# Attention value splitting into three bf16 parts: new storage layout, ACT/DVE division of labour, and a new DVE schedule for value parts and head sums

A Trainium2 kernel in raw Bass, reviewed for correctness before it was run.

## The reference

~~~python
import numpy as np
import jax
import jax.numpy as jnp
def _softmax(x, axis=-1):
    return jax.nn.softmax(x, axis=axis)
def _gelu(x):
    return jax.nn.gelu(x, approximate=True)
def _silu(x):
    return jax.nn.silu(x)
def _sigmoid(x):
    return jax.nn.sigmoid(x)
def _layernorm(x, axis=-1, eps=1e-5):
    m = jnp.mean(x, axis=axis, keepdims=True)
    v = jnp.var(x, axis=axis, keepdims=True)
    return (x - m) / jnp.sqrt(v + eps)
def _scatter_add(tgt, idx, src, axis=0):
    return tgt.at[idx].add(src)
def _segment_sum(src, seg, n):
    return jax.ops.segment_sum(src, seg, n)
kernel_name = 'mk_adj_resnorm_d2_adj_512_10e2f9'
def setup_inputs(seed: int = 0):
    np.random.seed(seed)
    _w = jnp.asarray
    def _rec_inputs():
        import jax
        import jax.numpy as jnp
        _gk = jax.random.key(seed)
        x = -0.0005207 + 1.001 * jax.random.normal(jax.random.fold_in(_gk, 1), (16, 1024, 512), jnp.float32)
        _w = (1.0 + jnp.arange(1024, dtype=jnp.float32)) ** -0.5
        _w = _w / _w.mean()
        _pij = jnp.clip(0.015625 * _w[:, None] * _w[None, :], 0.0, 1.0)
        _a = jax.random.uniform(jax.random.fold_in(_gk, 2), (16, 1024, 1024)) < _pij
        _a = jnp.logical_or(_a, jnp.eye(1024, dtype=bool))
        _af = _a.astype(jnp.float32)
        adj = _af
        return x, adj
    x, adj = _rec_inputs()
    def _L0_gnn_setup():
        import jax, jax.numpy as jnp
        import numpy as np
        N = 4096
        F_IN = 512
        UNITS = 64
        HEADS = 8
        NEG_BIG = -10000000000.0
        key = jax.random.key(seed)
        ks = jax.random.split(key, 7)
        X = jax.random.normal(ks[0], (1, N, F_IN), dtype=jnp.float32)
        A = (jax.random.uniform(ks[1], (1, N, N)) < 0.008).astype(jnp.float32)
        A = jnp.maximum(A, jnp.eye(N, dtype=jnp.float32)[None])
        glorot = lambda k, shp: jax.random.uniform(k, shp, jnp.float32, -1.0, 1.0) * jnp.sqrt(6.0 / (shp[-2] + shp[-1]))
        W = glorot(ks[2], (HEADS, F_IN, UNITS))
        b = jnp.zeros((HEADS, UNITS), dtype=jnp.float32)
        a_self = glorot(ks[3], (HEADS, UNITS, 1))[..., 0]
        a_neigh = glorot(ks[4], (HEADS, UNITS, 1))[..., 0]
        return {'X': X, 'A': A, 'W': W, 'b': b, 'a_self': a_self, 'a_neigh': a_neigh}
    _L0_gnn_all = _L0_gnn_setup()
    _L0_gnn_in = {k: v for k, v in _L0_gnn_all.items() if k in ('W', 'b', 'a_self', 'a_neigh', )}
    del _L0_gnn_all
    def _L1_gnn_setup():
        import jax, jax.numpy as jnp
        import numpy as np
        EPS = 1e-06
        key = jax.random.key(seed)
        k1, k2, k3 = jax.random.split(key, 3)
        B, N, F, O = (8, 4096, 512, 512)
        x = jax.random.normal(k1, (B, N, F), dtype=jnp.float32)
        adj = jax.random.uniform(k2, (B, N, N), dtype=jnp.float32)
        W = jax.random.normal(k3, (O, 2 * F), dtype=jnp.float32) * (1.0 / np.sqrt(2 * F))
        return {'x': x, 'adj': adj, 'W': W}
    _L1_gnn_all = _L1_gnn_setup()
    _L1_gnn_in = {k: v for k, v in _L1_gnn_all.items() if k in ('W', )}
    del _L1_gnn_all
    return {
        "x": x,
        "adj": adj,
        "L0_gnn_W": _L0_gnn_in["W"],
        "L0_gnn_b": _L0_gnn_in["b"],
        "L0_gnn_a_self": _L0_gnn_in["a_self"],
        "L0_gnn_a_neigh": _L0_gnn_in["a_neigh"],
        "L1_gnn_W": _L1_gnn_in["W"],
    }
def reference(x, adj, L0_gnn_W, L0_gnn_b, L0_gnn_a_self, L0_gnn_a_neigh, L1_gnn_W):
    import jax
    import jax.numpy as jnp
    def _L0_gnn_ref(X, A, W, b, a_self, a_neigh):
        import jax, jax.numpy as jnp
        import numpy as np
        N = 4096
        F_IN = 512
        UNITS = 64
        HEADS = 8
        NEG_BIG = -10000000000.0
        feats = jnp.einsum('bnf,hfu->bhnu', X, W)
        e_self = jnp.einsum('bhnu,hu->bhn', feats, a_self)
        e_neigh = jnp.einsum('bhnu,hu->bhn', feats, a_neigh)
        dense = e_self[..., :, None] + e_neigh[..., None, :]
        dense = jax.nn.leaky_relu(dense, negative_slope=0.2)
        dense = dense + NEG_BIG * (1.0 - A[:, None, :, :])
        att = jax.nn.softmax(dense, axis=-1)
        out = jnp.einsum('bhij,bhju->bhiu', att, feats) + b[None, :, None, :]
        out = out.transpose(0, 2, 1, 3).reshape(X.shape[0], X.shape[1], HEADS * UNITS)
        return jax.nn.relu(out)
    def _L1_gnn_ref(x, adj, W):
        import jax, jax.numpy as jnp
        import numpy as np
        EPS = 1e-06
        deg = jnp.sum(adj, axis=-1, keepdims=True)
        agg = jnp.einsum('bij,bjf->bif', adj, x) / jnp.maximum(deg, EPS)
        cat = jnp.concatenate([x, agg], axis=2)
        out = jnp.einsum('bnf,of->bno', cat, W)
        return jax.nn.relu(out)
    x = _layernorm(x + _L0_gnn_ref(x, adj, L0_gnn_W, L0_gnn_b, L0_gnn_a_self, L0_gnn_a_neigh), axis=-1)
    x = _layernorm(x + _L1_gnn_ref(x, adj, L1_gnn_W), axis=-1)
    return x
_drawn_inputs = setup_inputs
def setup_inputs(seed=0):
    import zlib
    import numpy as np
    out = dict(_drawn_inputs(seed))
    spreads = {'L0_gnn_b': (0.0, 0.1)}
    factors = {}
    for name, (base, spread) in spreads.items():
        noise = np.random.default_rng([zlib.crc32(name.encode()), seed]).standard_normal(out[name].shape)
        drawn = base * np.exp(spread * noise) if base else spread * noise
        out[name] = jnp.asarray(drawn.astype(out[name].dtype))
    for name, factor in factors.items():
        out[name] = (out[name] * factor).astype(out[name].dtype)
    return out
~~~

## The kernel before

This version passed the check below.

Parts that the change does not touch are left out, as marked.

~~~python
from contextlib import ExitStack
import concourse.bass as bass
from concourse import mybir
F32 = mybir.dt.float32
F32R = mybir.dt.float32r
BF16 = mybir.dt.bfloat16
F16 = mybir.dt.float16
F8 = mybir.dt.float8e4
U16 = mybir.dt.uint16
ALU = mybir.AluOpType
ACT = mybir.ActivationFunctionType
AX = mybir.AxisListType
P = 128
LN_EPS = 1e-5
DEG_EPS = 1e-6
SLOPE = 0.2
STEP = 2.0 ** 100
X1_SCALE = 2.0 ** 11
MASK_SLOTS = 8
STEP_SLOTS = 4
PARTS = 3
EDGE = 0x00C0
UPPER_UNIT = 2.0 ** -9
LOWER_UNIT = -2.0
class Signal:
    def __init__(self, sem, per_batch):
        self.sem, self.per_batch = sem, per_batch
    def at(self, batch, count):
        assert 0 < count <= self.per_batch
        return batch * self.per_batch + count
def gat_sage_kernel(nc, x, adj, gat_w, gat_b, gat_self, gat_neigh, sage_w, out):
    B, N, D = x.shape
    H, _, U = gat_w.shape
    T = N // P
    KC = D // P
    HALF = T // 2
    U1 = U + 1
    HU = H * U
    SC = 2 * H
    BANK = 512
    TPB = BANK // P
    QPB = 3
    GROUPS = (T + QPB - 1) // QPB
    AGG_BANKS = ((0, 1, 2, 6), (7, 3, 0, 1))
    O1_BANKS = (4, 6)
    EARLY = 4
    ADJ_BANKS = (3, 7)
    ADJ_SLOTS = 3
    XT_BANKS = (6, 7, 6, 7, 0, 1, 0, 1)
    FT_BANKS = (0, 1, 4, 5, 4, 5, 4, 5)
    TURN_AT = (10, 13, 18, 21)
    FIRST, SECOND = slice(0, HALF), slice(HALF, T)
    CHAIN = 4 + 4 * T
    with ExitStack() as ctx:
        def sb(name, shape, dt):
            return ctx.enter_context(nc.sbuf_tensor(name, shape, dt))
        def sem(name):
            return ctx.enter_context(nc.semaphore(name))
# ... lines 59 to 61 left out
        ones16 = sb("ones16", [SC, P], F32)
        bias_bc = sb("bias_bc", [P, HU], F32)
        w0h = sb("w0h", [P, KC, HU], F32R)
        w0l = sb("w0l", [P, KC, HU], F32R)
        wah_wide = sb("wah_wide", [P, (KC - 1) * SC + P], F32R)
        wal_wide = sb("wal_wide", [P, (KC - 1) * SC + P], F32R)
        wah, wal = (w[:, 0:KC * SC].rearrange("p (c n) -> p c n", c=KC) for w in (wah_wide, wal_wide))
        w1h = sb("w1h", [P, 2 * KC, D], F32R)
        w1l = sb("w1l", [P, 2 * KC, D], F32R)
        xs = sb("xs", [P, T, D], F32)
        x1_parts = sb("x1_parts", [P, 2, T, D], F16)
        x1h, x1l = x1_parts[:, 0], x1_parts[:, 1]
        pool32 = x1_parts[:, :, :, :].rearrange("p k t d -> p (k t d)").bitcast(F32)
        HEAD = 2 * T * U1
        HALF_HEAD = T * U1
        def head_of(words):
            return words.rearrange("p (k t u) -> p k t u", k=2, t=T)
        val32 = [head_of(pool32[:, 0:HEAD]), head_of(pool32[:, T * D - HEAD:T * D])]
        lower = pool32[:, HEAD:HEAD + HALF_HEAD].rearrange("p (t u) -> p t u", u=U1)
        feat = sb("feat", [P, T, H, U1], F32)
        trh = sb("trh", [P, KC, HALF * P], F32R)
        trl = sb("trl", [P, KC, HALF * P], F32R)
        adj_nat = sb("adj_nat", [P, ADJ_SLOTS, N], F32)
        lead_x = adj_nat[:, 0:2].rearrange("p s (k d) -> p (s k) d", k=2)
        adj_halves = [adj_nat[:, s].bitcast(BF16).rearrange("p (n z) -> p n z", z=2)[:, :, 1] for s in range(ADJ_SLOTS)]
        adj_t = sb("adj_t", [P, T, N], U16)
        def low_bytes(words):
            return words.bitcast(F8).rearrange("p (n k) -> p k n", k=2)[:, 0]
        def high_bytes(words):
            return words.bitcast(F8).rearrange("p (n k) -> p k n", k=2)[:, 1]
        sc_row = sb("sc_row", [SC, N], F32)
        s_bc = sb("s_bc", [P, 2, N], F32)
        x1t_h = sb("x1t_h", [P, KC, P], F32R)
        x1t_l = sb("x1t_l", [P, KC, P], F32R)
        step = sb("step", [P, STEP_SLOTS, N], U16)
        tail_x = step[:, :, :].rearrange("p s n -> p (s n)").bitcast(F32).rearrange("p (t d) -> p t d", t=HALF)
        mask = sb("mask", [P, MASK_SLOTS, N], U16)
        rest32 = [head_of(sb(f"rest32_{i}", [P, HEAD], F32)[:]) for i in range(2)]
        third = sb("third", [P, 2, 2, T, U1], BF16)
        def upper_half(words):
            return words.bitcast(BF16).rearrange("p k t (u z) -> p k t u z", z=2)[:, :, :, :, 1]
        val = [(upper_half(val32[i]), upper_half(rest32[i]), third[:, i]) for i in range(2)]
        sc_nat = sb("sc_nat", [P, T, SC], F32)
        nmax16 = sb("nmax16", [SC, 2], F32)
        diag_first = sb("diag_first", [SC, SC], F32)
        diag16 = sb("diag16", [SC, SC], F32)
        nmax = sb("nmax", [P, SC], F32)
        n_step = sb("n_step", [P, T, H], F32)
        dn = sb("dn", [P, T, H], F32)
        ts = sb("ts", [P, T, H], F32)
        ts_hi = sb("ts_hi", [P, T, H], F32)
        key_w = sb("key_w", [P, 2, T, H], F32)
        qry_exp = sb("qry_exp", [P, T, H], F32)
        qry_w = sb("qry_w", [P, T, H], F32)
# ... lines 116 to 130 left out
        y_out = mask32[:, 2 * D:4 * D].rearrange("p (s d) -> p s d", s=2)
        w_raw = feat[:, 0:4, :, :].rearrange("p a b c -> p (a b c)")[:, 0:KC * HU].rearrange(
            "p (c n) -> p c n", c=KC)
        a_bc = z
# ... lines 135 to 137 left out
        six = ctx.enter_context(nc.psum_tensor("six", [P, 6 * BANK], F32))
        bank = [six[:, k * BANK:(k + 1) * BANK] for k in range(6)]
        pair = ctx.enter_context(nc.psum_tensor("pair", [P, 2 * BANK], F32))
# ... lines 141 to 150 left out
        def signal(name, per_batch):
            return Signal(sem(name), per_batch)
        xt_ps = signal("xt_ps", T)
        xt_hi = signal("xt_hi", T)
# ... lines 155 to 157 left out
        ft_ps = signal("ft_ps", T)
        ft_sb = signal("ft_sb", T)
        sc_ps = signal("sc_ps", 2)
        sc_f32 = signal("sc_f32", 2)
# ... lines 162 to 166 left out
        max_ps = signal("max_ps", 1)
        weights_in = signal("weights_in", 3)
        weights = signal("weights", 3)
        qry_ok = signal("qry_ok", 1)
        ones_ok = signal("ones_ok", 1)
        chain = signal("chain", CHAIN)
        s_stored = signal("s_stored", 2 * 16)
        s_in = [signal(f"s_in{i}", 16 * H // 2) for i in range(2)]
        stepped = signal("stepped", H * T)
        masked = signal("masked", H * T)
        mask_used = signal("mask_used", H * (T - 1))
        val_f32 = signal("val_f32", H + 1)
        val_rest = signal("val_rest", H + 1)
        val_p2 = signal("val_p2", H + 1)
        sums_ps = signal("sums_ps", H * GROUPS)
        lower_ok = signal("lower_ok", H * GROUPS)
        head_ok = signal("head_ok", H * GROUPS)
        deg_ps = signal("deg_ps", 1)
        deg_max = signal("deg_max", 1)
        rdeg_ok = signal("rdeg_ok", 1)
        rden_ok = signal("rden_ok", 2)
        ln0_norm = signal("ln0_norm", T)
        ln0_sum = signal("ln0_sum", T)
        ln0_mv = signal("ln0_mv", T)
        ln0_sd = signal("ln0_sd", T)
# ... lines 192 to 209 left out
        def rows(v):
            return v.rearrange("h u -> (h u)").partition_broadcast(P)
        s_dram = nc.dram_tensor("self_scores", [H, N], F32, kind="Internal").ap()
        def col(c):
            return slice(c * P, (c + 1) * P)
        N_CONST = 8
        turnstile = sem("turnstile")
# ... lines 217 to 309 left out
        def _(pool):
            pool.memset(ident[:], 0.0).then_inc(pool_const, 1)
            pool.wait_ge(pool_const, 1)
            pool.affine_select(out=ident[:], in_=ident[:], compare_op=ALU.not_equal, fill=1.0, base=0,
                               pattern=[[-1, P]], channel_multiplier=1).then_inc(consts, 1)
            pool.wait_ge(consts, 1)
            pool.tensor_copy(ident_bf[:], ident[:]).then_inc(consts, 1)
            pool.memset(ones16[:], 1.0).then_inc(consts, 1)
            pool.memset(ones_bf[:], 1.0).then_inc(consts, 1)
            pool.memset(eps[:, 0:1], LN_EPS / X1_SCALE ** 2).then_inc(consts, 1)
            pool.memset(eps[:, 1:2], LN_EPS * X1_SCALE ** 2).then_inc(consts, 1)
            pool.memset(wah_wide[:].bitcast(F32), 0.0).then_inc(consts, 1)
            pool.memset(wal_wide[:].bitcast(F32), 0.0).then_inc(consts, 1)
            with pool.Fori(0, B) as b:
                def norm(t):
                    if t >= 2:
                        pool.wait_ge(ln0_sum.sem, ln0_sum.at(b, t - 1))
                    pool.tensor_tensor(z[:, t % 2].rearrange("p (h u) -> p h u", h=H), feat[:, t, :, 0:U],
                                       rden[:, t, :].unsqueeze(2).broadcast_to([P, H, U]),
                                       ALU.mult).then_inc(ln0_norm.sem, 1)
                def x1_low(t):
                    pool.wait_ge(x1_ok.sem, x1_ok.at(b, t + 1))
                    pool.tensor_tensor(x1l[:, t, :], xs[:, t, :], x1h[:, t, :], ALU.subtract).then_inc(x1_lo.sem, 1)
                pool.wait_ge(rden_ok.sem, rden_ok.at(b, 1))
                pool.wait_ge(ln0_norm.sem, ln0_norm.at(b, 1))
                norm(1)
                norm(2)
                for t in range(T):
                    x1_low(t)
                    if t == 0:
                        pool.wait_ge(rden_ok.sem, rden_ok.at(b, 2))
                    if t + 3 < T:
                        norm(t + 3)
        @block.scalar
        def _(act):
            def copy(o, i, scale=1.0):
                return act.activation(o, i, ACT.Copy, scale=scale)
            for c in range(2 * KC):
                act.wait_ge(w1_ps, c + 1)
                copy(w1h[:, c, :], bank[c % 2][:]).then_inc(w1_hi, 1)
            def x_high(b, t):
                act.wait_ge(xt_ps.sem, xt_ps.at(b, t + 1))
                copy(trh[:, :, col(t % HALF)],
                     bank[XT_BANKS[t]][:].rearrange("p (k n) -> p k n", k=KC)).then_inc(xt_hi.sem, 1)
            def score_rows(b, i):
                act.wait_ge(sc_ps.sem, sc_ps.at(b, i + 1))
                half = slice(i * HALF * P, (i + 1) * HALF * P)
                copy(sc_row[:, half], bank[6][0:SC, :]).then_inc(sc_f32.sem, 1)
            def batch(b, more):
                def make_step(g):
                    h, jt = divmod(g, T)
                    if g >= STEP_SLOTS:
                        act.wait_ge(masked.sem, masked.at(b, g - STEP_SLOTS + 1))
                    if jt == 0:
                        loaded = s_in[h % 2]
                        act.wait_ge(loaded.sem, loaded.at(b, 16 * (h // 2 + 1)))
                        stand(act)
                    act.activation(step[:, g % STEP_SLOTS], s_bc[:, h % 2], ACT.Sigmoid, scale=STEP,
                                   bias=n_step[:, jt, h:h + 1]).then_inc(stepped.sem, 1)
                def weight_exp(o, a, k):
                    act.wait_ge(weights_in.sem, weights_in.at(b, 3))
                    act.activation(o, a[:], ACT.Exp, scale=k).then_inc(weights.sem, 1)
                score_rows(b, 1)
                weight_exp(key_w[:, 0], dn, 1.0)
                weight_exp(key_w[:, 1], dn, SLOPE)
                weight_exp(qry_exp[:], ts_hi, SLOPE - 1.0)
                for g in range(H * T):
                    make_step(g)
                    if more and g - 9 in TURN_AT:
                        if g - 9 == TURN_AT[0]:
                            act.wait_ge(ft_ps.sem, ft_ps.at(b, T))
                        x_high(b + 1, TURN_AT.index(g - 9))
                def x1_parts_of(t):
                    act.wait_ge(ln0_nb.sem, ln0_nb.at(b, t + 1))
                    act.activation(x1h[:, t, :], xs[:, t, :], ACT.Identity, bias=nb[:, t:t + 1],
                                   scale=rs[:, t:t + 1]).then_inc(x1_hi.sem, 1)
                    act.wait_ge(x1_hi.sem, x1_hi.at(b, t + 1))
                    act.activation(xs[:, t, :], xs[:, t, :], ACT.Identity, bias=nb[:, t:t + 1],
                                   scale=rs[:, t:t + 1]).then_inc(x1_ok.sem, 1)
                def x1t_high(t):
                    act.wait_ge(x1t_ps.sem, x1t_ps.at(b, t + 1))
                    if t >= 1:
                        act.wait_ge(o1_ps.sem, o1_ps.at(b, t))
                    copy(x1t_h[:], bank[5][:].rearrange("p (k n) -> p k n", k=KC)).then_inc(x1t_hi.sem, 1)
                for t in range(T):
                    act.wait_ge(ln0_mv.sem, ln0_mv.at(b, t + 1))
                    act.activation(sd[:, t:t + 1], mv[:, t, 1:2], ACT.Sqrt, bias=eps[:, 0:1],
                                   scale=1.0 / X1_SCALE ** 2).then_inc(ln0_sd.sem, 1)
                    x1_parts_of(t)
                    if more and t == 1:
                        score_rows(b + 1, 0)
                    if t == 5:
                        x1t_high(0)
                def agg_high(half):
                    for f in range(KC):
                        act.wait_ge(agg_ps.sem, agg_ps.at(b, half * KC + f + 1))
                        copy(trh[:, f, :], bank[AGG_BANKS[half][f]][:]).then_inc(aggt_hi.sem, 1)
                def by_degree(t):
                    if t == 0:
                        act.wait_ge(rdeg_ok.sem, rdeg_ok.at(b, 1))
                    act.wait_ge(o2_ps.sem, o2_ps.at(b, t + 1))
                    if t >= 2:
                        act.wait_ge(o_sum.sem, o_sum.at(b, t - 1))
                    copy(o2s[:, t % 2], bank[2][:], rdeg[:, t:t + 1]).then_inc(o2_sb.sem, 1)
                def ln1_root(t):
                    act.wait_ge(ln1_mv.sem, ln1_mv.at(b, t + 1))
                    act.activation(sd1[:, t % 2:t % 2 + 1], mv1[:, t % 2, 1:2], ACT.Sqrt,
                                   bias=eps[:, 1:2]).then_inc(ln1_sd.sem, 1)
                agg_high(0)
                x1t_high(1)
                for t in range(T):
                    if more and t >= HALF + 1:
                        act.wait_ge(o2_ps.sem, o2_ps.at(b, t))
                        x_high(b + 1, t - 1)
                    if more and t == T - 1:
                        act.wait_ge(o2_ps.sem, o2_ps.at(b, T))
                        x_high(b + 1, T - 1)
                    by_degree(t)
# ... lines 428 to 436 left out
            score_rows(0, 0)
            act.wait_ge(ft_ps.sem, ft_ps.at(0, HALF))
            for t in range(HALF, T):
                x_high(0, t)
            with act.Fori(0, B - 1) as b:
                batch(b, True)
            batch(B - 1, False)
        @block.vector
        def _(dve):
            dve.wait_ge(w_in[0], 16 * KC)
            dve.tensor_copy(w0h[:], w_raw).then_inc(w_ready, 1)
            dve.wait_ge(w_ready, 1)
            dve.tensor_tensor(w0l[:], w_raw, w0h[:].bitcast(F32), ALU.subtract).then_inc(w_ready, 1)
            dve.wait_ge(w_in[1], 32)
            dve.wait_ge(consts, N_CONST)
# ... lines 452 to 456 left out
                    dve.tensor_reduce(wa32[:, c, k * H:(k + 1) * H], prod[:, 0].rearrange("p (h u) -> p h u", h=H),
                                      AX.X, ALU.add).then_inc(wa_step, 1)
                    dve.wait_ge(wa_step, n + 2)
                    n += 2
            dve.tensor_copy(wah, wa32[:]).then_inc(w_ready, 1)
            dve.wait_ge(w_ready, 3)
            dve.tensor_tensor(wal, wa32[:], wah.bitcast(F32),
                              ALU.subtract).then_inc(w_ready, 1)
            for c in range(2 * KC):
                dve.wait_ge(w1_hi, c + 1)
                dve.tensor_tensor(w1l[:, c, :], bank[c % 2][:], w1h[:, c, :].bitcast(F32),
                                  ALU.subtract).then_inc(w1_lo, 1)
            def value_parts(b, h, tiles=slice(0, T)):
                count = 1 if tiles.stop == HALF else h + 2
                n = tiles.stop - tiles.start
                first, second, last = (part[:, :, tiles] for part in val[h % 2])
                whole, rest = val32[h % 2][:, :, tiles], rest32[h % 2][:, :, tiles]
                if h >= 2:
                    dve.wait_ge(sums_ps.sem, sums_ps.at(b, (h - 1) * GROUPS))
                dve.tensor_tensor(whole, feat[:, tiles, h, :].unsqueeze(1).broadcast_to([P, 2, n, U1]),
                                  key_w[:, :, tiles, h:h + 1].to_broadcast([P, 2, n, U1]),
                                  ALU.mult).then_inc(val_f32.sem, 1)
                dve.wait_ge(val_f32.sem, val_f32.at(b, count))
                dve.tensor_tensor(rest, whole, first, ALU.subtract).then_inc(val_rest.sem, 1)
                dve.wait_ge(val_rest.sem, val_rest.at(b, count))
                dve.tensor_tensor(last, rest, second, ALU.subtract).then_inc(val_p2.sem, 1)
            def head_sums(b, h, k0, k1):
                q0, q1 = k0 * QPB, min(T, k1 * QPB)
                n = q1 - q0
                at = 3 * (h % 2) + k0
                sums = six[:, at * BANK:(at + k1 - k0) * BANK].rearrange("p (g c) -> p g c", c=BANK)[
                    :, :, 0:min(n, QPB) * 2 * U1].rearrange("p g (q k u) -> p g q k u", k=2, u=U1)
                def split(v):
                    return v.rearrange("p (g q) u -> p g q u", g=k1 - k0)
                scaled = split(lower[:, q0:q1])
                factor = split(qry_w[:, q0:q1, h:h + 1]).to_broadcast([P, k1 - k0, n // (k1 - k0), U1])
                dve.wait_ge(sums_ps.sem, sums_ps.at(b, h * GROUPS + k1))
                dve.tensor_tensor(scaled, sums[:, :, :, 1, :], factor, ALU.mult).then_inc(lower_ok.sem, k1 - k0)
                dve.wait_ge(lower_ok.sem, lower_ok.at(b, h * GROUPS + k1))
                dve.tensor_tensor(split(feat[:, q0:q1, h, :]), sums[:, :, :, 0, :], scaled,
                                  ALU.add).then_inc(head_ok.sem, k1 - k0)
            def ones_column(b):
                dve.memset(feat[:, :, :, U:U1], 1.0).then_inc(ones_ok.sem, 1)
            def x_low(b, t):
                dve.wait_ge(xt_hi.sem, xt_hi.at(b, t + 1))
                c = t % HALF
                dve.tensor_tensor(trl[:, :, col(c)], bank[XT_BANKS[t]][:].rearrange("p (k n) -> p k n", k=KC),
                                  trh[:, :, col(c)].bitcast(F32), ALU.subtract).then_inc(xt_lo.sem, 1)
            def adj_rows(b, t):
                dve.wait_ge(at_ps.sem, at_ps.at(b, t + 1))
# ... lines 507 to 509 left out
            def feature_rows(b, t):
                dve.wait_ge(ft_ps.sem, ft_ps.at(b, t + 1))
                dve.tensor_tensor(feat[:, t, :, 0:U], bank[FT_BANKS[t]][:].rearrange("p (h u) -> p h u", h=H),
                                  bias_bc[:].rearrange("p (h u) -> p h u", h=H), ALU.add).then_inc(ft_sb.sem, 1)
            def first_maximum(b):
                dve.wait_ge(sc_f32.sem, sc_f32.at(b, 1))
# ... lines 516 to 519 left out
            def batch(b, more):
                steps = [0]
                def tick():
                    steps[0] += 1
                    return 1
                dve.wait_ge(sc_f32.sem, sc_f32.at(b, 2))
                dve.tensor_reduce(nmax16[:, 1:2], sc_row[:, HALF * P:N], AX.X, ALU.max).then_inc(chain.sem, tick())
# ... lines 527 to 537 left out
                dve.wait_ge(chain.sem, chain.at(b, steps[0]))
                n_of = nmax[:, H:SC].unsqueeze(1).broadcast_to([P, T, H])
                dve.tensor_tensor(dn[:], sc_nat[:, :, H:SC], n_of, ALU.subtract).then_inc(weights_in.sem, 1)
                dve.tensor_tensor(ts[:], sc_nat[:, :, 0:H], n_of, ALU.add).then_inc(chain.sem, tick())
                dve.tensor_scalar(n_step[:], sc_nat[:, :, H:SC], STEP, None, ALU.mult).then_inc(weights_in.sem, 1)
                dve.wait_ge(chain.sem, chain.at(b, steps[0]))
                dve.tensor_scalar(ts_hi[:], ts[:], 0.0, None, ALU.max).then_inc(weights_in.sem, 1)
                feature_rows(b, 5)
                for s in range(2):
                    dve.wait_ge(y_stored[s], b * (16 * T // 2) + 16)
                dve.wait_ge(ft_sb.sem, ft_sb.at(b, HALF))
                dve.wait_ge(weights.sem, weights.at(b, 2))
                dve.wait_ge(ones_ok.sem, ones_ok.at(b, 1))
                value_parts(b, 0, FIRST)
                dve.wait_ge(at_sb.sem, at_sb.at(b, T))
                def mask_word(g):
                    h, jt = divmod(g, T)
                    dve.wait_ge(stepped.sem, stepped.at(b, g + 1))
                    if g >= MASK_SLOTS:
                        h0, j0 = divmod(g - MASK_SLOTS, T)
                        if j0 == T - 1:
                            dve.wait_ge(sums_ps.sem, sums_ps.at(b, (h0 + 1) * GROUPS))
                        else:
                            dve.wait_ge(mask_used.sem, mask_used.at(b, h0 * (T - 1) + j0 + 1))
                    dve.tensor_tensor(mask[:, g % MASK_SLOTS], adj_t[:, jt, :], step[:, g % STEP_SLOTS],
                                      ALU.logical_shift_left).then_inc(masked.sem, 1)
                mask_word(0)
                feature_rows(b, 6)
                mask_word(1)
                feature_rows(b, 7)
                mask_word(2)
                mask_word(3)
                dve.wait_ge(ft_sb.sem, ft_sb.at(b, T))
                value_parts(b, 0, SECOND)
                mask_word(4)
                mask_word(5)
                dve.wait_ge(weights.sem, weights.at(b, 3))
                dve.tensor_scalar(qry_w[:], qry_exp[:], UPPER_UNIT / LOWER_UNIT, None,
                                  ALU.mult).then_inc(qry_ok.sem, 1)
                for g in range(6, H * T):
                    h, jt = divmod(g, T)
                    mask_word(g)
                    if more and g - 7 in TURN_AT:
                        x_low(b + 1, TURN_AT.index(g - 7))
                    if jt == 3 and h >= 1:
                        if h == 1:
                            dve.wait_ge(qry_ok.sem, qry_ok.at(b, 1))
                        head_sums(b, h - 1, 0, 2)
                        head_sums(b, h - 1, 2, 3)
                    if jt == (4 if h else 6) and h < H - 1:
                        value_parts(b, h + 1)
                dve.wait_ge(head_ok.sem, head_ok.at(b, (H - 1) * GROUPS))
                dve.reciprocal(rden[:, :, 0:H - 1].unsqueeze(3), feat[:, :, 0:H - 1, U:U1]).then_inc(chain.sem, tick())
                def last_head_rows(i, tiles):
                    dve.wait_ge(head_ok.sem, head_ok.at(b, (H - 1) * GROUPS + (1 if i == 0 else GROUPS)))
                    dve.reciprocal(rden[:, tiles, H - 1:H].unsqueeze(3),
                                   feat[:, tiles, H - 1:H, U:U1]).then_inc(rden_ok.sem, 1)
                head_sums(b, H - 1, 0, 1)
                last_head_rows(0, slice(0, QPB))
                dve.wait_ge(chain.sem, chain.at(b, steps[0]))
                dve.wait_ge(rden_ok.sem, rden_ok.at(b, 1))
                dve.tensor_tensor(z[:, 0].rearrange("p (h u) -> p h u", h=H), feat[:, 0, :, 0:U],
                                  rden[:, 0, :].unsqueeze(2).broadcast_to([P, H, U]),
                                  ALU.mult).then_inc(ln0_norm.sem, 1)
                def ln0_residual(t):
# ... lines 603 to 618 left out
                def x1t_low(t):
                    dve.wait_ge(x1t_hi.sem, x1t_hi.at(b, t + 1))
                    dve.tensor_tensor(x1t_l[:], bank[5][:].rearrange("p (k n) -> p k n", k=KC),
                                      x1t_h[:].bitcast(F32), ALU.subtract).then_inc(x1t_lo.sem, 1)
                ln0_residual(0)
                for t in range(T):
# ... lines 625 to 628 left out
                    if t < 2:
                        head_sums(b, H - 1, 1 + t, 2 + t)
                    if t == 0:
                        dve.wait_ge(deg_ps.sem, deg_ps.at(b, 1))
# ... lines 633 to 636 left out
                    if t == 1:
                        last_head_rows(1, slice(QPB, T))
                    if more and t == 1:
                        first_maximum(b + 1)
                    if more and 2 <= t < 2 + HALF:
                        feature_rows(b + 1, t - 2)
                    if t == 6:
                        x1t_low(0)
                def ln1(t):
                    s = t % 2
                    if t >= 2:
                        dve.wait_ge(y_ok.sem, y_ok.at(b, t - 1))
                    if more and t == T - 1:
                        ones_column(b + 1)
                    if more and t >= HALF + 1:
                        x_low(b + 1, t - 1)
                        adj_rows(b + 1, 2 * (t - HALF - 1))
                        adj_rows(b + 1, 2 * (t - HALF - 1) + 1)
                    dve.wait_ge(o2_sb.sem, o2_sb.at(b, t + 1))
                    dve.tensor_tensor(z[:, s], bank[O1_BANKS[s]][:], o2s[:, s], ALU.add).then_inc(o_sum.sem, 1)
                    if more and t == T - 1:
                        x_low(b + 1, T - 1)
                    dve.wait_ge(o_sum.sem, o_sum.at(b, t + 1))
# ... lines 660 to 666 left out
                def ln1_end(t):
# ... lines 668 to 672 left out
                    dve.tensor_scalar(y_out[:, s], z[:, s], mv1[:, s, 0:1], rs1[:, s:s + 1],
                                      ALU.subtract, ALU.mult).then_inc(y_ok.sem, 1)
                def agg_low(half):
                    for f in range(KC):
                        dve.wait_ge(aggt_hi.sem, aggt_hi.at(b, half * KC + f + 1))
                        dve.tensor_tensor(trl[:, f, :], bank[AGG_BANKS[half][f]][:], trh[:, f, :].bitcast(F32),
                                          ALU.subtract).then_inc(aggt_lo.sem, 1)
                agg_low(0)
                x1t_low(1)
# ... lines 682 to 710 left out
        def _(pe):
# ... lines 712 to 723 left out
            pe.wait_ge(consts, N_CONST)
            def split_product(o, lh, ll, rh, rl, first=True, last=True):
                n = len(lh)
                for k in range(n):
# ... lines 728 to 747 left out
            def features(b, t):
                pe.wait_ge(xt_lo.sem, xt_lo.at(b, t + 1))
                if t >= 4:
                    pe.wait_ge(ft_sb.sem, ft_sb.at(b, t - 1))
                c = t % HALF
                split_product(bank[FT_BANKS[t]][:], [trh[:, k, col(c)] for k in range(KC)],
# ... lines 754 to 761 left out
            def batch(b, more):
# ... lines 763 to 773 left out
                def key_tile(h, jt, queries):
                    g = h * T + jt
                    pe.wait_ge(masked.sem, masked.at(b, g + 1))
                    stand(pe)
                    words = mask[:, g % MASK_SLOTS]
                    sides = (high_bytes(words), low_bytes(words))
                    for q in queries:
                        k, i = divmod(q, QPB)
                        for kind in range(2):
                            at = (2 * i + kind) * U1
                            for part in range(PARTS):
                                ins = mm(bank[3 * (h % 2) + k][:, at:at + U1],
                                         sides[kind][:, col(q)],
                                         val[h % 2][part][:, kind, jt, :],
                                         jt == 0 and i == 0 and kind == 0 and part == 0,
                                         jt == T - 1)
                        if jt == T - 1 and (i == QPB - 1 or q == T - 1):
                            ins.then_inc(sums_ps.sem, 1)
                    if jt < T - 1 and q == T - 1:
                        ins.then_inc(mask_used.sem, 1)
                features(b, 6)
                features(b, 7)
                for h in range(H):
                    pe.wait_ge(val_p2.sem, val_p2.at(b, h + 2 if h else 1))
                    if h >= 2:
                        pe.wait_ge(head_ok.sem, head_ok.at(b, (h - 1) * GROUPS))
                    for jt in range(T):
                        if more and h * T + jt in TURN_AT:
                            turn_x(b + 1, TURN_AT.index(h * T + jt))
                        if h == 0 and jt == HALF:
                            pe.wait_ge(val_p2.sem, val_p2.at(b, 2))
                        if h < H - 1 or jt < T - EARLY:
                            key_tile(h, jt, range(T))
                        elif jt == T - 1:
                            for queries in (range(0, QPB), range(QPB, T)):
                                for late_jt in range(T - EARLY, T):
                                    key_tile(h, late_jt, queries)
                    if h == H - 1:
                        for q in range(T):
                            for jt in range(T):
                                ins = mm(bank[7][:, q:q + 1], low_bytes(adj_t[:, jt])[:, col(q)], ones_bf[:], jt == 0, jt == T - 1)
                        ins.then_inc(deg_ps.sem, 1)
                if more:
                    scores(b + 1, 0)
                    features(b + 1, 0)
                    features(b + 1, 1)
                    pe.wait_ge(head_ok.sem, head_ok.at(b, H * GROUPS))
                    features(b + 1, 2)
                    features(b + 1, 3)
                    pe.wait_ge(sc_f32.sem, sc_f32.at(b + 1, 1))
                    pe.wait_ge(ft_sb.sem, ft_sb.at(b + 1, 2))
                    stand(pe)
                def aggregate(half, f, jt, part):
                    r = (x1h, x1l)[part]
                    ins = mm(bank[AGG_BANKS[half][f]][:], r[:, jt, col(f)],
                             low_bytes(adj_t[:, jt])[:, half * HALF * P:(half + 1) * HALF * P],
                             jt == 0 and part == 0, jt == T - 1 and part == 1)
                    if jt == T - 1 and part == 1:
                        ins.then_inc(agg_ps.sem, 1)
                def turn_x1(t):
# ... lines 834 to 845 left out
                def neighbours(t):
                    if t == 0:
                        pe.wait_ge(aggt_lo.sem, aggt_lo.at(b, KC))
                    else:
                        pe.wait_ge(o2_sb.sem, o2_sb.at(b, t))
                    at = col(t % HALF)
                    for k in range(KC):
                        if t == HALF:
                            pe.wait_ge(aggt_lo.sem, aggt_lo.at(b, KC + k + 1))
                        ins = split_product(bank[2][:], [trh[:, k, at]], [trl[:, k, at]], [w1h[:, KC + k, :]],
                                            [w1l[:, KC + k, :]], first=k == 0, last=k == KC - 1)
                    ins.then_inc(o2_ps.sem, 1)
                def aggregate_first(jt, part):
                    part_ok = (x1_hi, x1_lo)[part]
                    pe.wait_ge(part_ok.sem, part_ok.at(b, jt + 1))
                    stand(pe)
                    for f in range(KC):
                        aggregate(0, f, jt, part)
                    if jt == 0 and part == 0:
                        pe.wait_ge(deg_max.sem, deg_max.at(b, 1))
                        stand(pe)
                    for f in range(2):
                        aggregate(1, f, jt, part)
                for jt in range(T):
                    aggregate_first(jt, 0)
                    aggregate_first(jt, 1)
                    if jt == 1:
                        if more:
                            pe.wait_ge(ft_sb.sem, ft_sb.at(b + 1, HALF))
                        else:
                            pe.wait_ge(head_ok.sem, head_ok.at(b, H * GROUPS))
                        turn_x1(0)
                    if jt == 4:
                        own(0)
                turn_x1(1)
                for t in range(T):
                    if t < 2:
                        pe.wait_ge(aggt_lo.sem, aggt_lo.at(b, t + 1))
                        stand(pe)
                        for jt in range(T):
                            for part in range(2):
                                aggregate(1, 2 + t, jt, part)
                    neighbours(t)
# ... lines 889 to 907 left out
            for t in range(HALF):
                features(0, t)
            pe.wait_ge(ft_sb.sem, ft_sb.at(0, 2))
            for t in range(HALF, T):
                turn_x(0, t)
# ... lines 913 to 917 left out
_INS = ["x", "adj", "L0_gnn_W", "L0_gnn_b", "L0_gnn_a_self", "L0_gnn_a_neigh", "L1_gnn_W"]
def kernel(**inputs):
# ... lines 920 to 925 left out
    for name in _INS:
        a = _np.ascontiguousarray(inputs[name])
        arrays[f"in_{name}_dram"] = a
        args.append(nc.dram_tensor(f"in_{name}_dram", a.shape, _mybir.dt.from_np(a.dtype), kind="ExternalInput").ap())
    out = nc.dram_tensor("out_0_dram", inputs["x"].shape, _mybir.dt.float32, kind="ExternalOutput").ap()
# ... lines 931 to 934 left out
~~~

## The change

The per-head weighted features are still split into three bf16 parts, but the first two parts are now made by ScalarE copies, which round, instead of being read as the strided upper halves of fp32 words. All three parts become dense rows with a padded pitch of 66, laid over the fp16 `x1_parts` storage, while one fp32 buffer `val32` holds the running remainder and is updated in place. VectorE's three value steps and its head sums are spread over the mask words so that each ACT copy has time to finish. Two new signals, `val_p0` and `val_p1`, carry the handoff, and the freed fp32 scratch reduces SBUF use.

~~~diff
--- before.py
+++ after.py
@@ -70,15 +70,17 @@
         w1l = sb("w1l", [P, 2 * KC, D], F32R)
         xs = sb("xs", [P, T, D], F32)
         x1_parts = sb("x1_parts", [P, 2, T, D], F16)
         x1h, x1l = x1_parts[:, 0], x1_parts[:, 1]
-        pool32 = x1_parts[:, :, :, :].rearrange("p k t d -> p (k t d)").bitcast(F32)
-        HEAD = 2 * T * U1
-        HALF_HEAD = T * U1
-        def head_of(words):
-            return words.rearrange("p (k t u) -> p k t u", k=2, t=T)
-        val32 = [head_of(pool32[:, 0:HEAD]), head_of(pool32[:, T * D - HEAD:T * D])]
-        lower = pool32[:, HEAD:HEAD + HALF_HEAD].rearrange("p (t u) -> p t u", u=U1)
+        U2 = U1 + 1
+        PART = 2 * T * U2
+        pool16 = x1_parts[:, :, :, :].rearrange("p k t d -> p (k t d)").bitcast(BF16)
+        def parts_at(first):
+            rows_of = pool16[:, first:first + PARTS * PART].rearrange("p (s k t u) -> p s k t u", s=PARTS, k=2, t=T)
+            return [rows_of[:, i, :, :, 0:U1] for i in range(PARTS)]
+        val = [parts_at(0), parts_at(2 * T * D - PARTS * PART)]
+        val32 = sb("val32", [P, 2, T, U1], F32)
+        lower = sb("lower", [P, T, U1], F32)
         feat = sb("feat", [P, T, H, U1], F32)
         trh = sb("trh", [P, KC, HALF * P], F32R)
         trl = sb("trl", [P, KC, HALF * P], F32R)
         adj_nat = sb("adj_nat", [P, ADJ_SLOTS, N], F32)
@@ -95,13 +97,8 @@
         x1t_l = sb("x1t_l", [P, KC, P], F32R)
         step = sb("step", [P, STEP_SLOTS, N], U16)
         tail_x = step[:, :, :].rearrange("p s n -> p (s n)").bitcast(F32).rearrange("p (t d) -> p t d", t=HALF)
         mask = sb("mask", [P, MASK_SLOTS, N], U16)
-        rest32 = [head_of(sb(f"rest32_{i}", [P, HEAD], F32)[:]) for i in range(2)]
-        third = sb("third", [P, 2, 2, T, U1], BF16)
-        def upper_half(words):
-            return words.bitcast(BF16).rearrange("p k t (u z) -> p k t u z", z=2)[:, :, :, :, 1]
-        val = [(upper_half(val32[i]), upper_half(rest32[i]), third[:, i]) for i in range(2)]
         sc_nat = sb("sc_nat", [P, T, SC], F32)
         nmax16 = sb("nmax16", [SC, 2], F32)
         diag_first = sb("diag_first", [SC, SC], F32)
         diag16 = sb("diag16", [SC, SC], F32)
@@ -175,8 +172,10 @@
         stepped = signal("stepped", H * T)
         masked = signal("masked", H * T)
         mask_used = signal("mask_used", H * (T - 1))
         val_f32 = signal("val_f32", H + 1)
+        val_p0 = signal("val_p0", H + 1)
+        val_p1 = signal("val_p1", H + 1)
         val_rest = signal("val_rest", H + 1)
         val_p2 = signal("val_p2", H + 1)
         sums_ps = signal("sums_ps", H * GROUPS)
         lower_ok = signal("lower_ok", H * GROUPS)
@@ -328,8 +327,10 @@
                                        rden[:, t, :].unsqueeze(2).broadcast_to([P, H, U]),
                                        ALU.mult).then_inc(ln0_norm.sem, 1)
                 def x1_low(t):
                     pool.wait_ge(x1_ok.sem, x1_ok.at(b, t + 1))
+                    if t == 1:
+                        pool.wait_ge(sums_ps.sem, sums_ps.at(b, H * GROUPS))
                     pool.tensor_tensor(x1l[:, t, :], xs[:, t, :], x1h[:, t, :], ALU.subtract).then_inc(x1_lo.sem, 1)
                 pool.wait_ge(rden_ok.sem, rden_ok.at(b, 1))
                 pool.wait_ge(ln0_norm.sem, ln0_norm.at(b, 1))
                 norm(1)
@@ -368,14 +369,23 @@
                                    bias=n_step[:, jt, h:h + 1]).then_inc(stepped.sem, 1)
                 def weight_exp(o, a, k):
                     act.wait_ge(weights_in.sem, weights_in.at(b, 3))
                     act.activation(o, a[:], ACT.Exp, scale=k).then_inc(weights.sem, 1)
+                def part_of(i, h, tiles=slice(0, T)):
+                    before, done = ((val_f32, val_p0), (val_rest, val_p1))[i]
+                    act.wait_ge(before.sem, before.at(b, 1 if tiles.stop == HALF else h + 2))
+                    copy(val[h % 2][i][:, :, tiles], val32[:, :, tiles]).then_inc(done.sem, 1)
                 score_rows(b, 1)
                 weight_exp(key_w[:, 0], dn, 1.0)
                 weight_exp(key_w[:, 1], dn, SLOPE)
+                part_of(0, 0, FIRST)
                 weight_exp(qry_exp[:], ts_hi, SLOPE - 1.0)
+                part_of(1, 0, FIRST)
                 for g in range(H * T):
                     make_step(g)
+                    h, jt = divmod(g, T)
+                    if jt in (3, 4):
+                        part_of(jt - 3, h, slice(0, T) if h else SECOND)
                     if more and g - 9 in TURN_AT:
                         if g - 9 == TURN_AT[0]:
                             act.wait_ge(ft_ps.sem, ft_ps.at(b, T))
                         x_high(b + 1, TURN_AT.index(g - 9))
@@ -465,22 +475,27 @@
             for c in range(2 * KC):
                 dve.wait_ge(w1_hi, c + 1)
                 dve.tensor_tensor(w1l[:, c, :], bank[c % 2][:], w1h[:, c, :].bitcast(F32),
                                   ALU.subtract).then_inc(w1_lo, 1)
-            def value_parts(b, h, tiles=slice(0, T)):
-                count = 1 if tiles.stop == HALF else h + 2
+            def value_count(h, tiles):
+                return 1 if tiles.stop == HALF else h + 2
+            def value_whole(b, h, tiles=slice(0, T)):
                 n = tiles.stop - tiles.start
-                first, second, last = (part[:, :, tiles] for part in val[h % 2])
-                whole, rest = val32[h % 2][:, :, tiles], rest32[h % 2][:, :, tiles]
                 if h >= 2:
                     dve.wait_ge(sums_ps.sem, sums_ps.at(b, (h - 1) * GROUPS))
-                dve.tensor_tensor(whole, feat[:, tiles, h, :].unsqueeze(1).broadcast_to([P, 2, n, U1]),
+                if h >= 1:
+                    dve.wait_ge(val_p2.sem, val_p2.at(b, h + 1))
+                dve.tensor_tensor(val32[:, :, tiles], feat[:, tiles, h, :].unsqueeze(1).broadcast_to([P, 2, n, U1]),
                                   key_w[:, :, tiles, h:h + 1].to_broadcast([P, 2, n, U1]),
                                   ALU.mult).then_inc(val_f32.sem, 1)
-                dve.wait_ge(val_f32.sem, val_f32.at(b, count))
-                dve.tensor_tensor(rest, whole, first, ALU.subtract).then_inc(val_rest.sem, 1)
-                dve.wait_ge(val_rest.sem, val_rest.at(b, count))
-                dve.tensor_tensor(last, rest, second, ALU.subtract).then_inc(val_p2.sem, 1)
+            def value_rest(b, h, tiles=slice(0, T)):
+                dve.wait_ge(val_p0.sem, val_p0.at(b, value_count(h, tiles)))
+                dve.tensor_tensor(val32[:, :, tiles], val32[:, :, tiles], val[h % 2][0][:, :, tiles],
+                                  ALU.subtract).then_inc(val_rest.sem, 1)
+            def value_last(b, h, tiles=slice(0, T)):
+                dve.wait_ge(val_p1.sem, val_p1.at(b, value_count(h, tiles)))
+                dve.tensor_tensor(val[h % 2][2][:, :, tiles], val32[:, :, tiles], val[h % 2][1][:, :, tiles],
+                                  ALU.subtract).then_inc(val_p2.sem, 1)
             def head_sums(b, h, k0, k1):
                 q0, q1 = k0 * QPB, min(T, k1 * QPB)
                 n = q1 - q0
                 at = 3 * (h % 2) + k0
@@ -547,9 +562,11 @@
                     dve.wait_ge(y_stored[s], b * (16 * T // 2) + 16)
                 dve.wait_ge(ft_sb.sem, ft_sb.at(b, HALF))
                 dve.wait_ge(weights.sem, weights.at(b, 2))
                 dve.wait_ge(ones_ok.sem, ones_ok.at(b, 1))
-                value_parts(b, 0, FIRST)
+                value_whole(b, 0, FIRST)
+                value_rest(b, 0, FIRST)
+                value_last(b, 0, FIRST)
                 dve.wait_ge(at_sb.sem, at_sb.at(b, T))
                 def mask_word(g):
                     h, jt = divmod(g, T)
                     dve.wait_ge(stepped.sem, stepped.at(b, g + 1))
@@ -564,12 +581,14 @@
                 mask_word(0)
                 feature_rows(b, 6)
                 mask_word(1)
                 feature_rows(b, 7)
+                dve.wait_ge(ft_sb.sem, ft_sb.at(b, T))
+                value_whole(b, 0, SECOND)
                 mask_word(2)
+                value_rest(b, 0, SECOND)
                 mask_word(3)
-                dve.wait_ge(ft_sb.sem, ft_sb.at(b, T))
-                value_parts(b, 0, SECOND)
+                value_last(b, 0, SECOND)
                 mask_word(4)
                 mask_word(5)
                 dve.wait_ge(weights.sem, weights.at(b, 3))
                 dve.tensor_scalar(qry_w[:], qry_exp[:], UPPER_UNIT / LOWER_UNIT, None,
@@ -578,15 +597,22 @@
                     h, jt = divmod(g, T)
                     mask_word(g)
                     if more and g - 7 in TURN_AT:
                         x_low(b + 1, TURN_AT.index(g - 7))
-                    if jt == 3 and h >= 1:
+                    if jt == T - 1 and h < H - 1:
+                        value_whole(b, h + 1)
                         if h == 1:
                             dve.wait_ge(qry_ok.sem, qry_ok.at(b, 1))
-                        head_sums(b, h - 1, 0, 2)
-                        head_sums(b, h - 1, 2, 3)
-                    if jt == (4 if h else 6) and h < H - 1:
-                        value_parts(b, h + 1)
+                        if h >= 1:
+                            head_sums(b, h - 1, 0, 2)
+                    if jt == 0 and h >= 1:
+                        value_rest(b, h)
+                        if h >= 2:
+                            head_sums(b, h - 2, 2, 3)
+                    if jt == 2 and h >= 1:
+                        value_last(b, h)
+                head_sums(b, H - 2, 0, 2)
+                head_sums(b, H - 2, 2, 3)
                 dve.wait_ge(head_ok.sem, head_ok.at(b, (H - 1) * GROUPS))
                 dve.reciprocal(rden[:, :, 0:H - 1].unsqueeze(3), feat[:, :, 0:H - 1, U:U1]).then_inc(chain.sem, tick())
                 def last_head_rows(i, tiles):
                     dve.wait_ge(head_ok.sem, head_ok.at(b, (H - 1) * GROUPS + (1 if i == 0 else GROUPS)))
@@ -812,8 +838,9 @@
                         for q in range(T):
                             for jt in range(T):
                                 ins = mm(bank[7][:, q:q + 1], low_bytes(adj_t[:, jt])[:, col(q)], ones_bf[:], jt == 0, jt == T - 1)
                         ins.then_inc(deg_ps.sem, 1)
+                pe.wait_ge(head_ok.sem, head_ok.at(b, (H - 1) * GROUPS))
                 if more:
                     scores(b + 1, 0)
                     features(b + 1, 0)
                     features(b + 1, 1)
~~~

## The check

The check is the build for the chip, then a run in the instruction-level simulator with its race detector on. The run must end, and the outputs must be finite and agree with the reference within bounds. The ways it can end:

A. it passes
B. a data race: two accesses to the same memory (SBUF, PSUM or DRAM) that nothing orders, a PSUM bank conflict among them
C. a semaphore race: a wait that different increments can meet, or an increment or clear that is not ordered with a wait and can change what the wait sees
D. deadlock or hang: instructions wait on each other for ever, whether the build finds the cycle, the simulator stops, or the run times out
E. NaN or inf turns up in an output or on the way
F. wrong values: finite, but they differ from the reference by more than the check allows
G. a read of memory that was never written or still holds another tile's data, or an access out of bounds
H. the build refuses the kernel: no space, an operand or instruction that the hardware rules do not allow, or a check of the builder such as low-precision accumulation
I. the chip stops the program with an error

## The review, before the run

**Layout.** `PART = 2*T*U2` is 1056, so three parts take 3168 of the 8192 16-bit elements.
- `val[0]` covers 0..3168, inside x1h (0..4096). `val[1]` covers 5024..8192, inside x1l from tile 1 (4608..5120) onward.
- The two sets do not overlap. Rows start on 4-byte boundaries, and the pad column is never read because every view is `0:U1`.
- SBUF use falls: 12480 bytes per partition go (`rest32`, `third`) and 6240 arrive (`val32`, `lower`).
- All patterns have at most three free dims.

**x1 writes over val.**
- ACT's x1h writes overlay `val[0]`, last used by head 6. They follow `ln0_nb`, which follows DVE's `head_sums(b, H - 1, 0, 1)`. That waits for `sums_ps` 22, so PE has finished head 6.
- Pool's x1l tile 0 (4096..4608) touches neither set.
- Tile 1 reaches `val[1]`, and `sums_ps.at(b, H * GROUPS)` holds it until head 7 is finished. The `rden_ok` 2 wait already implied this.

**Next batch's val writes over x1.** ACT writes `val[0][0]` after `agg_high` has seen every `agg_ps`. Those aggregates follow every `x1_hi` and `x1_lo`. DVE's writes of part 2 come after its `aggt_hi` waits.

**`val32`, now a single buffer.** The chain is whole → `val_f32` → ACT part 0 → `val_p0` → rest in place → `val_rest` → ACT part 1 → `val_p1` → last → `val_p2`.
- Each read after write passes through a semaphore, same-engine ones included.
- Reuse by the next head is held by `val_p2.at(b, h + 1)`, exactly the count after `value_last(b, h - 1)`.
- FIRST and SECOND of head 0 touch disjoint tiles.
- ACT's overwrite of head h-2's parts is ordered by `sums_ps.at(b, (h - 1) * GROUPS)` in `value_whole`, then by `val_f32`.

**Counts.** Each val signal gets 1 (FIRST), 2 (SECOND) and 3..9 (heads 1..7), which matches `H + 1` = 9. `tiles.stop == HALF` separates FIRST correctly. `lower_ok` and `head_ok` still rise in head order: (0,0,2) at g=15, (0,2,3) at g=16, and so on to (5,2,3) at g=56. Head 6 follows the loop, then head 7.

**Deadlock, the place that deserves the least trust.**
- DVE blocks in `value_rest(b, h)` after mask word 8h. ACT reaches part 0 after step 8h+3, which needs `masked` 8h; 8h+1 are done.
- DVE blocks in `value_last` after word 8h+2. ACT's part 1 follows step 8h+4, which needs `masked` 8h+1, and `val_rest`, already given.
- For head 0, SECOND whole comes after word 1, and ACT waits for it after step 3, which needs no mask. Part 1 after step 4 needs `masked` 1.
- For FIRST, ACT waits after `weights` 2. DVE needs only `weights` 2 there, and its wait for 3 comes later.
- For the turned x tiles, DVE waits at g=17 for ACT's g=19. `part_of(0, 2)` comes before that `x_high`, and its `val_f32` 4 was given at g=15. The pairs 20/22, 25/27 and 28/30 close the same way.
- PE's turn at g=18 needs `val_p2` 4 (DVE g=18) and `head_ok` 3 (DVE g=16), both before DVE blocks at g=25.

**PSUM banks.** Head h waits for `head_ok` (h-1)*3; group 2 of head h-2 is read at DVE g=8h. Head 6's sums moved past mask word 63, so `masked` no longer orders its reads of banks 0..2 before `features(b + 1, 0)`. The new `pe.wait_ge(head_ok.sem, head_ok.at(b, (H - 1) * GROUPS))` covers that. DVE's head 6 sums need only `sums_ps` 21, so no cycle arises.

**`lower` reuse.** Writes to one range are eight mask words apart, or are separated by `lower_ok` and `head_ok` waits at the end.

**Numerics.** Rounded bf16 parts with exact fp32 remainders keep about 24 bits, at least as good as truncation. Copy adds no new function.

**Residual risk.** Removed names (`pool32`, `rest32`, `third`) might be used in lines not shown.

Chances: A 87%, B 5%, C 1%, D 3%, E 0.5%, F 1%, G 0.5%, H 1.5%, I 0.5%.

Forecast: A.

## The result

The version passed the check. It also gave the right result on a Trainium2 chip.

## An earlier try

An earlier version of this change failed with a data race:

~~~text
RaceCondition: Single-core race (core 0)
WRITE(val32) without proper synchronization with prior op READ(val32) which is DVE instruction #73, but this WRITE is only synchronized with DVE instructions through #72.
Prior Instruction I-1546 : DVE TensorTensor wait:S[val_p1]>=R[DVE_tmp_1537] out=[dt.bfloat16@x1_parts_set+2376:[[8192, 128], [528, 2], [66, 4], [1, 65]]] in=[dt.float32@val32_set+260:[[1040, 128], [520, 2], [1, 260]], dt.bfloat16@x1_parts_set+1320:[[8192, 128], [528, 2], [66, 4], [1, 65]]] op=AluOpType.subtract  update:S[val_p2]++1
Current Instruction I-1567 : DVE TensorTensor out=[dt.float32@val32_set:[[1040, 128], [1, 1040]]] in=[dt.float32@feat_set+65:[[4160, 128], [0, 2], [520, 8], [1, 65]], dt.float32@key_w_set+1:[[128, 128], [8, 16], [0, 65]]] op=AluOpType.mult  update:S[val_f32]++1
~~~

From that version to this one:

~~~diff
--- before.py
+++ after.py
@@ -476,18 +476,20 @@
                 dve.wait_ge(w1_hi, c + 1)
                 dve.tensor_tensor(w1l[:, c, :], bank[c % 2][:], w1h[:, c, :].bitcast(F32),
                                   ALU.subtract).then_inc(w1_lo, 1)
             def value_count(h, tiles):
                 return 1 if tiles.stop == HALF else h + 2
             def value_whole(b, h, tiles=slice(0, T)):
                 n = tiles.stop - tiles.start
                 if h >= 2:
                     dve.wait_ge(sums_ps.sem, sums_ps.at(b, (h - 1) * GROUPS))
+                if h >= 1:
+                    dve.wait_ge(val_p2.sem, val_p2.at(b, h + 1))
                 dve.tensor_tensor(val32[:, :, tiles], feat[:, tiles, h, :].unsqueeze(1).broadcast_to([P, 2, n, U1]),
                                   key_w[:, :, tiles, h:h + 1].to_broadcast([P, 2, n, U1]),
                                   ALU.mult).then_inc(val_f32.sem, 1)
             def value_rest(b, h, tiles=slice(0, T)):
                 dve.wait_ge(val_p0.sem, val_p0.at(b, value_count(h, tiles)))
                 dve.tensor_tensor(val32[:, :, tiles], val32[:, :, tiles], val[h % 2][0][:, :, tiles],
                                   ALU.subtract).then_inc(val_rest.sem, 1)
             def value_last(b, h, tiles=slice(0, T)):
                 dve.wait_ge(val_p1.sem, val_p1.at(b, value_count(h, tiles)))
@@ -831,18 +833,19 @@
                         elif jt == T - 1:
                             for queries in (range(0, QPB), range(QPB, T)):
                                 for late_jt in range(T - EARLY, T):
                                     key_tile(h, late_jt, queries)
                     if h == H - 1:
                         for q in range(T):
                             for jt in range(T):
                                 ins = mm(bank[7][:, q:q + 1], low_bytes(adj_t[:, jt])[:, col(q)], ones_bf[:], jt == 0, jt == T - 1)
                         ins.then_inc(deg_ps.sem, 1)
+                pe.wait_ge(head_ok.sem, head_ok.at(b, (H - 1) * GROUPS))
                 if more:
                     scores(b + 1, 0)
                     features(b + 1, 0)
                     features(b + 1, 1)
                     pe.wait_ge(head_ok.sem, head_ok.at(b, H * GROUPS))
                     features(b + 1, 2)
                     features(b + 1, 3)
                     pe.wait_ge(sc_f32.sem, sc_f32.at(b + 1, 1))
                     pe.wait_ge(ft_sb.sem, ft_sb.at(b + 1, 2))
~~~

## Why

The version passed the check, so each ordering below held in that run. Only the first is decided by a run that lacked it. The others are read from the code.

**The single `val32`, head 0 to head 1.** The change replaces the alternating fp32 buffers, two of `val32` and two of `rest32`, with one buffer, updated in place. `value_last(b, 0, SECOND)` reads tiles 4 to 7 of it. `value_whole(b, 1)` then overwrites all of it after mask word 7.

Both instructions are on VectorE, and the order in which they are issued did not satisfy the race detector. The earlier try lacked `dve.wait_ge(val_p2.sem, val_p2.at(b, h + 1))` and failed there. The tool's operands match this pair. The read starts at `val32_set+260`, which is tile 4. The write takes `feat_set+65` and `key_w_set+1`, which is head 1.

The tool's words "only synchronized with DVE instructions through #72" fit a count in the code:
- The instruction just before `value_last(b, 0, SECOND)` is `mask_word(3)`.
- Mask word 7 waits for `stepped` 8.
- ACT's step 7 waits for `masked` 4, the increment of mask word 3.

That path therefore ends one instruction short of the read. With the new wait, `value_whole(b, 1)` needs `val_p2` 2, which `value_last(b, 0, SECOND)` itself gives.

For later heads, `value_last(b, h)` follows mask word 8h+2, and step 8h+7 waits for the increment of word 8h+3. That indirect path would seem to cover the read, so head 0 looks like the only exposed case. Not run.

The wait cannot block for ever. `value_last` comes before `value_whole` in VectorE's own code, and its inputs come from ACT copies that do not need the later write.

**Head 6's sums and the next batch's features.** `head_sums(b, H - 2, 0, 2)` now stands after mask word 63. PE's last key tile waits only for the mask word, so `masked` no longer shows that banks 0 and 1 have been read. `features(b + 1, 0)` and `features(b + 1, 1)` write those banks. `pe.wait_ge(head_ok.sem, head_ok.at(b, (H - 1) * GROUPS))` waits for 21, the count after head 6.

VectorE's sums for head 6 need at most `sums_ps` 21, which PE gives before this wait, so there is no cycle. The earlier try lacked this line too, but its report names only `val32`. A version without this line alone was not run.

**Storage shared with x1.** `val[1]` begins at element 5024, inside x1l tile 1 (4608 to 5120). Pool's `x1_low(0)` runs before the `rden_ok` 2 wait and writes only 4096 to 4608. `x1_low(1)` waits for `sums_ps` 24. The earlier `rden_ok` 2 wait already implies that count. A set longer than 3584 elements would have reached tile 0, which has no such guard. The set is 3168.

**Handshakes with ACT.** For heads 1 to 7, VectorE reaches `value_rest(b, h)` after mask word 8h. ACT's copy comes after step 8h+3, which needs `masked` 8h, and VectorE has given 8h+1. At `value_last(b, h)`, ACT's copy follows step 8h+4, which needs `masked` 8h+1. The slack at `value_rest` is one word: by the code, calling it two words earlier, with `value_whole` still before it, would leave ACT's step 8h+3 waiting for a mask word that stands behind the call. Not run.

**Numerics.** Each remainder subtracts the bf16 part actually stored, so whatever rounding the ACT copy used is carried into the next part. The comparison with the reference passed. No error figure is shown.

## On a chip

This version gave the right result on a Trainium2 chip, so the simulator pass is backed by a run. Whether the earlier try's unordered overwrite would have spoiled a result on the chip rests on nothing shown: the Trainium skill's "VectorE: DVE Perf Modes" page reports a measured same-engine read after write that came out stale, whereas this was a write after a read.

## The review in hindsight

The forecast was right. The deciding step was "Reuse by the next head is held by `val_p2.at(b, h + 1)`, exactly the count after `value_last(b, h - 1)`": that is the wait whose absence broke the earlier try. The review also named the PE wait and gave the right reason, that head 6's sums moved past mask word 63.

Its text and its chances point different ways: the text gave deadlock the least trust, while the chances put a data race (5%) above a deadlock (3%). The place a run shows to be fragile is the same-engine reuse of the single `val32`. The review dealt with that correctly in one line, and did not ask what would order the pair without the wait. Following `stepped` 8 back to `masked` 4 would have shown that the indirect path ends just before `value_last(b, 0, SECOND)`.

## What to carry to other kernels

When two alternating buffers become one, find every reader of the old contents and check that a wait orders the next write after each of them, even when both are on one engine. The earlier try shows that an indirect path through other engines can stop one instruction short, so count where it ends. When a read moves past the signal that used to cover it, look again at every later writer of the same storage.
